# A change to a kernel

A Trainium2 kernel in raw Bass. Each change is traced through the code before it is run; then its result is given, and at the end why.

## The inputs

The reference program's inputs, by name, type and shape:

~~~text
L0_attn_x: float32 [2, 2048, 256]
L0_attn_Wq: float32 [256, 256]
L0_attn_bq: float32 [256]
L0_attn_Wk: float32 [256, 256]
L0_attn_bk: float32 [256]
L0_attn_Wv: float32 [256, 256]
L0_attn_bv: float32 [256]
L0_attn_Wo: float32 [256, 256]
L0_attn_bo: float32 [256]
L0_ffn_router_w: float32 [8, 256]
L0_ffn_w1: float32 [8, 256, 512]
L0_ffn_w2: float32 [8, 512, 256]
L1_attn_Wq: float32 [256, 256]
L1_attn_bq: float32 [256]
L1_attn_Wk: float32 [256, 256]
L1_attn_bk: float32 [256]
L1_attn_Wv: float32 [256, 256]
L1_attn_bv: float32 [256]
L1_attn_Wo: float32 [256, 256]
L1_attn_bo: float32 [256]
L1_ffn_Wg: float32 [8, 256]
L1_ffn_W1: float32 [8, 512, 256]
L1_ffn_W2: float32 [8, 256, 512]
L1_ffn_W3: float32 [8, 512, 256]
~~~

## The kernel

This version passes the check below. Parts that the changes do not touch are left out, as marked.

~~~python
import concourse.bass as bass
from concourse import mybir
from contextlib import ExitStack
F32 = mybir.dt.float32
BF16 = mybir.dt.bfloat16
F32R = mybir.dt.float32r
I32 = mybir.dt.int32
U32 = mybir.dt.uint32
ALU = mybir.AluOpType
ACT = mybir.ActivationFunctionType
AX = mybir.AxisListType.X
P = 128
N, D = 4096, 256
NB, L = 2, 2048
NT = N // P
BT = L // P
DC = D // P
E, H = 8, 512
HC = H // P
TOPK = 2
# ... lines 21 to 26 left out
ST0 = TOPK * N // P + E - 1
# ... lines 28 to 54 left out
def two_layers(nc, x, wqkv0, bq0, bkv0, wo0, bo0, rw0, w1_0, w2_0,
# ... lines 56 to 64 left out
    with ctx:
# ... lines 66 to 76 left out
        wo1_s = sb("wo1_s", [P, DC, D])
# ... lines 78 to 80 left out
        bv1_b = sb("bv1_b", [P, DC, P])
        bo0_s = sb("bo0_s", [P, D])
        bo1_s = sb("bo1_s", [P, D])
# ... lines 84 to 89 left out
        iota_t = sb("iota_t", [P, ST0])
        same_e = sb("same_expert", [P, P], BF16)
        earlier = sb("same_expert_earlier", [P, P], BF16)
# ... lines 93 to 102 left out
        xT_all = r3f[:, 0:DC * N].rearrange("p (c n) -> p c n", c=DC)
# ... lines 104 to 113 left out
        m_all = sb("m_all", [P, NB, 2, D])
# ... lines 115 to 118 left out
        def scratch(shape, dt=F32, reset=False):
# ... lines 120 to 131 left out
            elif len(shape) == 3:
                v = v.rearrange("p (a b c) -> p a b c", a=shape[0], b=shape[1])
            return v
        cosk_s, sink_s = scratch([BT * JR], reset=True), scratch([BT * 2 * JR])
# ... lines 136 to 147 left out
        base_f, headmask = scratch([ST0]), scratch([2, P // 2])
        top_v, top_i = scratch([NT, E]), scratch([NT, E]).bitcast(U32)
        base_i = scratch([ST0], I32)
# ... lines 151 to 153 left out
        past, past_d = scratch([E, ST0]), scratch([E, ST0])
# ... lines 155 to 165 left out
        y_id = sb("y_id", [P, ST0])
        slots0_v = slots0[:, :].rearrange("p (k t) -> p k t", k=TOPK)
        tile_r = sb("tile_r", [P, ST0], I32)
# ... lines 169 to 187 left out
        tile_e = sb("tile_e", [P, ST0], I32)
# ... lines 189 to 193 left out
        def work(shape, reset=False, split=False):
# ... lines 195 to 204 left out
            elif len(shape) == 3:
                v = v.rearrange("p (a b c) -> p a b c", a=shape[0], b=shape[1])
            elif len(shape) == 4:
                v = v.rearrange("p (a b c d) -> p a b c d", a=shape[0], b=shape[1], c=shape[2])
            return v
        bank = [ctx.enter_context(nc.psum_tensor(f"bank{i}", [P, 512], F32)) for i in range(4)]
        banks47 = ctx.enter_context(nc.psum_tensor("banks47", [P, 4, 512], F32))
# ... lines 212 to 238 left out
        sc0_out = [sem(f"rows_scattered_{i}") for i in range(NX - 4)]
        table_r = sem("tile_table_ready")
        top_de = sem("top_diff_and_exp")
        kvm_r, m_ps, m_sb = sem("ktv_masked"), sem("m_in_psum"), sem("m_ready")
        q_ps, q_sb, qprod, qrot = sem("q_in_psum"), sem("q_ready"), sem("q_products"), sem("q_rotated")
        tab_in, xq_in = x_in, [sem(f"x_tile_loaded_{i}") for i in range(4)]
        xq_r, ao_ps, ao_sb = sem("x_plus_bias_ready"), sem("attn0_in_psum"), sem("attn0_added")
        x1_out, x1_late = [sem(f"x1_stored_{i}") for i in range(4)], sem("last_x1_stored")
        xn1_out, xb1_out = sem2("xn1_stored"), sem2("xb1_stored")
        XB, ND = 4, 28
        T1 = 2 * ND
        NTR = ST0 - ND
        c_xg = work([XB, D], reset=True)
        c_xT = work([2, DC, P])
        c_r = work([2, H])
        c_w1 = rt[:, 0:2 * DC * H].rearrange("p (b c n) -> p b c n", b=2, c=DC)
        c_sq = work([2, H])
        c_y = work([XB, D])
        o = 2 * DC * H
        c_hi = rts[:, o:o + XB * H].rearrange("p (b c n) -> p b c n", b=XB, c=HC)
        o += XB * H
        c_lo = rts[:, o:o + XB * H].rearrange("p (b c n) -> p b c n", b=XB, c=HC)
        c_xhi = [wq1_hi[:, b, 0:2 * D].rearrange("p (c n) -> p c n", c=DC) for b in range(2)]
        c_xlo = [rws[:, XB * D:XB * D + 2 * D].rearrange("p (c n) -> p c n", c=DC), wq1_hi[:, :, 2 * D:3 * D]]
        c_w1hi, c_w1lo = (rts[:, k * DC * H:(k + 1) * DC * H].rearrange("p (c n) -> p c n", c=DC) for k in range(2))
        QB = 4
        q_tab = work([QB, 2, P])
        q_t = work([DC, P])
        q_x = work([4, DC, P])
        NE = NT - 16
        TB = (3, 0)
        NQ = NT // QT
        def q_banks(g):
            return (6, 7) if g == NQ - 1 else ((4, 5), (0, 7))[g % 2]
        zeros = rw[:, 6912 - D - 1:6912]
        zero_out = sem("zero_rows_stored")
        o_step = [1, 2] + [4 + (i * 65) // 24 for i in range(2, NE)]
        l_step = [max(0, k - 5) for k in o_step] + [46 + 3 * i // 2 for i in range(NT - NE)]
        QE = 6
        r_step = [0] * QE + [1 + (23 * (i - QE)) // 10 for i in range(QE, NT)]
        t_step = [max(i + 1, r_step[max(i - QB, 0)] + 8) if i >= 8 else i + 1 for i in range(NT)]
# ... lines 280 to 285 stand in the diff
            return xT_all[:, :, (i - NE) * P:(i - NE + 1) * P]
        w2_hi = r2s[:, :].rearrange("p (e n) -> p e n", e=E)
        xg_in = [sem(f"rows_loaded_{i}") for i in range(XB)]
        w1_r, cT_ps, cT_sb = sem("w1_copied"), sem("rows_T_in_psum"), sem("rows_T_ready")
        hT_ps, relu_sb, sq_r = sem("hT_in_psum"), sem("relu_ready"), sem("square_ready")
        hi_r, lo_c = sem("hidden_high_ready"), sem("hidden_low_ready")
        w2hi_r, w2lo_r = sem("w2_high_ready"), sem("w2_low_ready")
        y_ps, y_sb = sem("y_in_psum"), sem("y_ready")
        y_out = [sem(f"y_scattered_{i}") for i in range(XB)]
        sc0_out += y_out
        YO = 16 * TOPK * GT * NG // NX
        NU, DB = NT // 2, 4
        class Unit:
            def __init__(self, turn, k, width):
                self.turn, self.k, self.width = turn, k, width
                self.u, self.pair = width * turn + k, width // 2 * turn + k // 2
            def back(self, j):
                q = self.k - j
                return Unit(self.turn + q // self.width, q % self.width, self.width)
            def at_least(self, n):
                return not isinstance(self.turn, int) or self.u >= n
        d_x = work([DB, 2, D], reset=True)
        d_st, d_mv = work([2, 2, 6]), work([2, 2, 2])
        d_sd, d_rs, d_nm = work([2, 2]), work([2, 2]), work([2, 2])
        d_xb = work([2, 2, D])
        d_y = rt[:, 0:3 * L // 2].rearrange("p (b k i n) -> p b k i n", b=3, k=TOPK, i=2)
        d_xn = rt[:, 3 * L // 2:3 * L // 2 + 4 * D].rearrange("p (b i n) -> p b i n", b=2, i=2)
        d_hi, d_lo = (rts[:, o:o + 4 * D].rearrange("p (b c n) -> p b c n", b=2, c=DC)
                      for o in (3 * L // 2 + 4 * D, 3 * L // 2 + 8 * D))
        dy_in = [sem(f"expert_results_loaded_{i}") for i in range(3)]
        x1_r = sem("x1_complete")
        qk1_ps, qk1_sb, vs_ps, v1_sb = sem("qk1_in_psum"), sem("qk1_ready"), sem("values_scores_in_psum"), sem("v1_ready")
        xlo_d, sc_kept = sem("rows_T_low_ready"), sem("scores_kept")
        wq1_r, xb_r, bo1_ps = sem("wqkv1_split"), sem("bias_added_to_x1"), sem("bias_of_values_in_psum")
        NP = NH1 // 2
        e_y = work([4, D], reset=True)
        e_xb = work([2, D])
        e_o = work([2, D])
        e_oT = work([2, DC, P])
        e_pT = work([NP, P])
        work([44])
# ... lines 327 to 392 left out
        def _(sp):
# ... lines 394 to 418 left out
            for m in range(XP, NPR):
# ... lines 420 to 431 left out
                elif m == 12:
# ... lines 433 to 437 left out
            def load_late_const(k):
                if k == 0:
                    sp.wait_ge(q_ps, NQ)
                big = ((wqkv1_s[:, :, 0:3 * D], wqkv1.rearrange("(c p) n -> p c n", p=P)),
                       (wo1_s[:, :, :], wo1.rearrange("(c p) n -> p c n", p=P)),
                       (wqkv1_s[:, :, 3 * D:3 * D + E], wg1.rearrange("(c p) n -> p c n", p=P)),
                       (bqk1_s[:, :], bqk1[:, :]),
                       (bo1_s[:, :], bo1.partition_broadcast(P)))
                if k < len(big):
                    sp.dma_start(big[k][0], big[k][1]).then_inc(consts_b, 16)
                elif k < len(big) + 4:
# ... lines 449 to 466 left out
            def load_tables(i):
                if i >= QB:
                    sp.wait_ge(qprod, i - QB + 1)
                p0 = (i % BT) * P
                sp.dma_start(q_tab[:, i % QB, 0, :], cos_q[:, p0:p0 + P]).then_inc(tab_in[i % QB], 16)
                sp.dma_start(q_tab[:, i % QB, 1, :], sin_q[:, L + p0:L + p0 + P]).then_inc(tab_in[i % QB], 16)
            def load_xq(i):
                if i >= NE:
                    sp.wait_ge(ao_ps, i - NE + 1)
                elif i >= 4:
                    sp.wait_ge(x1_out[i % 4], 16 * (i // 4))
                sp.dma_start(x_tile(i), rows(x, i).rearrange("p (c n) -> p c n", c=DC)).then_inc(xq_in[i % 4], 16)
            def store_x1(i):
                sp.wait_ge(ao_sb, i + 1)
                sp.dma_start(rows(x1_d, i).rearrange("p (c n) -> p c n", c=DC), x_tile(i))\
                  .then_inc(x1_out[i % 4] if i < NE else x1_late, 16)
# ... lines 483 to 504 left out
            for t in range(XB, ST0 + 8):
                if t < ST0:
                    load_rows(t)
                while stored < NE and o_step[stored] + 5 <= t:
# ... lines 509 to 517 left out
            assert stored == NE
            def load_x1(u):
# ... lines 520 to 522 left out
                if 2 * u == NE:
                    sp.wait_ge(x1_late, 16 * (NT - NE))
# ... lines 525 to 540 left out
            for i in range(4):
                sp.wait_ge(x1_out[i], 16 * (NE // 4))
            sp.wait_ge(cT_ps, NTR)
            sp.wait_ge(sq_r, ST0)
            for u in range(DB):
                load_x1(u)
            for i in range(XB):
                sp.wait_ge(y_out[i], YO + 16 * len(range(i, ST0, XB)))
            for u in range(3):
                load_y(u)
            for i in range(NE, NT):
# ... lines 552 to 560 left out
            for u in range(NU):
                store_unit(u)
                if u + 3 < NU:
# ... lines 564 to 566 left out
                if u == NU - 2:
# ... lines 568 to 570 left out
            for par in range(2):
                sp.wait_ge(xn1_out[par], 16 * (NU // 2))
                sp.wait_ge(xb1_out[par], 16 * (NU // 2))
# ... lines 574 to 595 left out
            for u in range(2, NT // 2):
# ... lines 597 to 603 left out
                elif SR // 2 + 3 < u < SR // 2 + 6:
                    load_w13(Step(0, 0), [u - SR // 2 - 4])
                elif u == SR // 2 + 6:
# ... lines 607 to 622 left out
        def _(pe):
# ... lines 624 to 687 left out
            def rank(g):
                pe.wait_ge(hotb_r, g + 1)
                if g >= 1:
                    pe.wait_ge(slot_r, g)
                    pe.wait_ge(before_r, g)
                else:
                    pe.wait_ge(made, 3)
                out_r = bank[7][:, (g % 2) * GT * E:(g % 2 + 1) * GT * E]
                hb = hot_b[:, g % 2, :]
                pe.matmul(out_r, upper[:, :], hb, start=True, stop=False)
                pe.matmul(out_r, ones[:, :], span_e, start=False, stop=False)
                pe.matmul(out_r, ones[:, :], over_mid(n_before[:, g % 2, :], GT),
                          start=False, stop=False)
                for k in range(1, GT):
                    last = pe.matmul(out_r, ones[:, :], hot_pad[:, g % 2, (GT - 1 - k) * E:(2 * GT - 1 - k) * E],
                                     start=False, stop=k == GT - 1)
                last.then_inc(rank_ps, 1)
            def project(g):
                if g == 0:
                    pe.wait_ge(wkv_r, 4)
                    pe.wait_ge(v_sb, NPR)
                    pe.wait_ge(lg_sb, NPR)
                if g == 1:
                    pe.wait_ge(axlo_r, NPR)
                    pe.wait_ge(table_r, 1)
                hi, lo = xhi_all[:, :, g * QT * P:(g + 1) * QT * P], xlo_all[:, g, :, :]
                for r in range(DC):
                    if g == NQ - 1 and r == 0:
                        pe.wait_ge(kvm_r, NB)
                    elif g >= 2:
                        pe.wait_ge(q_sb, 2 * (g - 2) + r + 1)
                    n = 0
                    for c in range(DC):
                        for w, x in ((wq_hi, hi), (wq_hi, lo), (wq_lo, hi)):
                            last = pe.matmul(bank[q_banks(g)[r]][:, :], w[:, c, r * P:(r + 1) * P], x[:, c, :],
                                             start=n == 0, stop=n == 3 * DC - 1)
                            n += 1
                    if r == DC - 1:
                        last.then_inc(q_ps, 1)
            def attend(i):
# ... lines 728 to 737 stand in the diff
                pe.wait_ge(kvm_r, b + 1)
                if b == 0:
                    pe.wait_ge(k_sb, NPR)
                for r in range(2):
                    for g in range(2):
                        for c in range(2):
                            o = 64 * g + 32 * c
                            last = pe.matmul(bank[1 + b][o:o + 32, r * D:(r + 1) * D],
                                             kvm[b][64 * c:64 * c + 64, g, r * 32:(r + 1) * 32],
                                             wo0_s[64 * c:64 * c + 64, g, :], start=True, stop=True)
                last.then_inc(m_ps, 1)
            for m in range(NPR + 1):
                if m == 1:
                    biases(0)
                    values(0)
                if m < NPR:
                    transpose_pair(m)
                if m >= 2:
                    rank(m - 2)
                    biases(m - 1)
                    values(m - 1)
                if m >= 1:
                    keys(m - 1)
                if m >= 3:
                    key_value(m - 3)
            key_value(NPR - 2)
            rank(NPR - 1)
            pe.wait_ge(before_r, NG)
            total = bank[7][:, 2 * GT * E:2 * GT * E + E]
            pe.matmul(total, ones[:, :], span_e[:, 0:E], start=True, stop=False)
            pe.matmul(total, ones[:, :], n_before[:, NG % 2, :], start=False, stop=True).then_inc(rank_ps, 1)
            project(0)
            project(1)
            project(2)
            key_value(NPR - 1)
            def transpose_rows(g):
                tiles = (2 * g, 2 * g + 1) if g < ND else (g + ND,)
                for t in tiles:
                    pe.wait_ge(xg_in[t % XB], 32 * (t // XB) + 16)
                if g == 0:
# ... lines 778 to 819 left out
            def result0(t):
                if t == 0:
                    pe.wait_ge(table_r, 3)
                e2 = pe.value_load(tile_e[0:1, t:t + 1], min_val=0, max_val=E - 1)
                done = t | 1 if t < T1 else t
                pe.wait_ge(hi_r, done + 1)
                pe.wait_ge(lo_c, done + 1)
                if t == 0:
                    pe.wait_ge(q_sb, 2 * NQ)
                    pe.wait_ge(w2lo_r, E)
                    pe.wait_ge(kvm_r, NB)
                if t >= 2:
                    pe.wait_ge(y_sb, t - 1)
                n = 0
                for h, w, o in ((c_hi, w2_hi, 0), (c_lo, w2_hi, 0), (c_hi, r1s, DC * H)):
                    for c in range(HC):
                        last = pe.matmul(bank[6 + t % 2][:, 0:D], hidden_T(h, t, c),
                                         w[:, ds(e2, 1), o + c * D:o + (c + 1) * D],
                                         start=n == 0, stop=n == 3 * HC - 1)
                        n += 1
                last.then_inc(y_ps, 1)
            for g in range(3, NQ):
                if g == NQ - 1:
                    transpose_rows(0)
                project(g)
                if g - 3 in range(NB):
                    weigh_values(g - 3)
            for d in range(ND):
                transpose_rows(d + 1)
                hidden_pair(d)
                if d >= 1:
                    result0(2 * d - 2)
                    result0(2 * d - 1)
                for i in range(NE):
                    if o_step[i] in (2 * d + 1, 2 * d + 2):
                        attend(i)
            for t in range(T1, ST0 + 2):
                if t + 1 < ST0:
                    transpose_rows(group(t + 1))
                if t < ST0:
                    hidden0(t)
# ... lines 861 to 869 stand in the diff
                if v.at_least(2):
                    pe.wait_ge(xlo_d, ND + v.u - 1)
                par = v.k % 2
                for c in range(DC):
                    for i in range(2):
                        last = pe.transpose(bank[par][:, (2 * c + i) * P:(2 * c + i + 1) * P],
                                            d_xn[:, par, i, c * P:(c + 1) * P], ident[:, :])
                last.then_inc(aT_ps, 1)
            def queries_keys(v, halves=range(2), banks=(2, 3)):
                pe.wait_ge(xlo_d, ND + v.u + 1)
                for b in halves:
                    if v.at_least(1):
                        pe.wait_ge(qk1_sb, 4 * v.u + 2 * b - 2)
                    for j in (2 * b, 2 * b + 1):
                        k = 0
                        for c in range(DC):
                            for w, x in ((wq1_hi, d_hi), (wq1_hi, d_lo), (wq1_lo, d_hi)):
                                last = pe.matmul(bank[banks[b]][:, j % 2 * D:(j % 2 + 1) * D], w[:, c, j * P:(j + 1) * P],
                                                 x[:, v.k % 2, c, :], start=k == 0, stop=k == 3 * DC - 1)
                                k += 1
                    last.then_inc(qk1_ps, 1)
            def values_scores(v):
                if v.at_least(1):
                    pe.wait_ge(bo1_ps, 2)
                else:
                    pe.wait_ge(ao_sb, NT)
                if v.at_least(2):
                    pe.wait_ge(sc_kept, v.u - 1)
                par = v.k % 2
                for i in range(2):
                    k = 0
                    for c in range(DC):
                        for x, w in ((d_hi, wq1_hi), (d_lo, wq1_hi), (d_hi, wq1_lo)):
                            last = pe.matmul(bank[4 + par * 2 + i][:, 0:D + E], x[:, par, c, i * P:(i + 1) * P],
                                             w[:, c, 2 * D:3 * D + E], start=k == 0, stop=k == 3 * DC - 1)
                            k += 1
                last.then_inc(vs_ps, 1)
            def project_before(v):
                queries_keys(v.back(1))
                values_scores(v.back(1))
            for i in range(NE, NT):
# ... lines 911 to 919 stand in the diff
                for k in range(2):
                    transpose_unit(Unit(m, k, 2))
                    project_before(Unit(m, k, 2))
            last_u = Unit(NU // 2 - 1, 1, 2)
            pe.wait_ge(xlo_d, ND + NU)
            values_scores(last_u)
            queries_keys(last_u, [0])
            pe.wait_ge(sc_kept, NU)
            for h in range(2):
                last = pe.transpose(bank[0][:, h * P:(h + 1) * P], sc_by_h[:, h, :], ident[:, :])
            last.then_inc(rank1, 1)
            def count(s, r, bk):
                pe.wait_ge(part_r, 2 * s.t + r + 1)
                pe.matmul(bank[bk][:, D:D + 1], same_e[:, :], e_part[:, r:r + 1], start=True, stop=True).then_inc(cnt_ps, 1)
            def scores(s):
                if s.at_least(1):
                    pe.wait_ge(sub_r, s.t)
                else:
                    pe.wait_ge(v1_sb, NU)
                for j in range(2):
                    for b in range(2):
                        q = s.t * P + BLK * b
                        for g in range(4):
                            last = pe.matmul(banks47[BLK * b:BLK * b + BLK, g, BLK * j:BLK * j + BLK],
                                             qk_all[DK * g:DK * g + DK, j, q:q + BLK],
                                             qk_all[DK * g:DK * g + DK, DC + j, q:q + BLK],
                                             start=True, stop=True, tile_position=(DK * g, BLK * b))
                last.then_inc(s_ps, 1)
            def step_e(s, search=False, extra=None):
                if s.at_least(1) and in_range(s, NT):
                    scores(s)
                if s.at_least(1) and in_range(s.back(1), NT):
                    b = s.back(1)
                    pe.wait_ge(p_r, b.t + 1)
                    if b.at_least(1):
                        pe.wait_ge(pT_sb, b.t)
                    for g in range(NP):
                        last = pe.transpose(bank[0][:, g * P:(g + 1) * P],
                                            e_p[:, b.par, 2 * g:2 * g + 2, :], ident[:, :])
                    last.then_inc(pT_ps, 1)
                if search:
                    count(s, 0, 3)
                if s.at_least(3) and in_range(s.back(3), NT):
# ... lines 963 to 966 left out
                    for c in range(DC):
                        last = pe.matmul(bank[2][:, D:2 * D], e_oT[:, b.par, c, :], wo1_s[:, c, :],
# ... lines 969 to 1023 left out
            queries_keys(last_u, [1], (2, 1))
            arrive(pe)
            pe.wait_ge(qk1_sb, 4 * NU - 4)
# ... lines 1027 to 1045 left out
            def hidden(s, first=False, last_expert=False):
# ... lines 1047 to 1049 left out
                for hb in range(HC):
                    if hb >= 2 or s.at_least(1):
                        pe.wait_ge(h1_r, HC * s.t + hb - 1)
                    elif hb == 1:
# ... lines 1054 to 1108 left out
        def _(act):
# ... lines 1110 to 1149 left out
            def copy_q(g):
# ... lines 1151 to 1153 left out
                for r in range(DC):
                    act.activation(xT_all[:, r, g * QT * P:(g + 1) * QT * P], bank[q_banks(g)[r]][:, :], ACT.Identity,
# ... lines 1156 to 1208 left out
            for g in range(1, NQ - 1):
# ... lines 1210 to 1216 left out
                if g - 3 in range(NB):
                    b = g - 3
                    act.wait_ge(m_ps, b + 1)
                    act.activation(m_all[:, b, :, :], bank[1 + b][:, :].rearrange("p (r n) -> p r n", r=2), ACT.Copy)\
# ... lines 1221 to 1238 left out
            def copy_y(t):
# ... lines 1240 to 1242 left out
                act.activation(c_y[:, t % XB, :], bank[6 + t % 2][:, 0:D], ACT.Copy).then_inc(y_sb, 1)
# ... lines 1244 to 1265 left out
            for t in range(T1, ST0 + 3):
                if t + 1 < ST0:
                    copy_rows_T(t + 1)
                copy_y(t - 3)
                if t < ST0:
# ... lines 1271 to 1315 left out
            for k in range(DB):
                step_d(Unit(0, k, DB))
            with act.Fori(1, NU // DB) as m:
                for k in range(DB):
                    step_d(Unit(m, k, DB))
            step_d(Unit(NU // DB, 0, DB), more=False)
            last_u = Unit(NU // DB - 1, DB - 1, DB)
# ... lines 1323 to 1397 left out
            def step_f(s, e, more=True):
                for hb in range(HC):
# ... lines 1400 to 1405 left out
                    elif hb == DC:
# ... lines 1407 to 1430 left out
        def _(dve):
# ... lines 1432 to 1459 left out
            def rotate(m):
# ... lines 1461 to 1465 left out
                tb = 2 * m % BT
# ... lines 1467 to 1475 left out
            def rotate_add(m):
                marked()
                k4 = a_kr[:, m % 2, :].rearrange("p (j h n) -> p j h n", j=2, n=JR)[:, :, :, 0:JS]
                dve.tensor_tensor(k4, k4, k_t.rearrange("p j r h n -> p j (r h) n"), ALU.add).then_inc(krot, 1)
# ... lines 1480 to 1491 left out
            def choose(g):
# ... lines 1493 to 1503 left out
                dve.tensor_tensor(hot_b[:, g % 2, :], hot[:, g % 2, 0, :], hot[:, g % 2, 1, :], ALU.add).then_inc(hotb_r, 1)
                dve.wait_ge(hotb_r, g + 1)
                with nc.allow_low_precision(reason="counts up to 256 are exact in bfloat16"):
                    mark(dve.tensor_reduce(here, hot_b[:, g % 2, :].rearrange("p (t e) -> p e t", t=GT), AX, ALU.add))
# ... lines 1508 to 1511 left out
                    dve.tensor_tensor(n_before[:, (g + 1) % 2, :], n_before[:, g % 2, :], here, ALU.add).then_inc(before_r, 1)
            def place(g):
# ... lines 1514 to 1520 left out
                with nc.allow_low_precision(reason="slots are whole numbers"):
                    dve.tensor_reduce(slots0_v[:, :, GT * g:GT * (g + 1)],
                                      prod.rearrange("p (k t e) -> p k t e", k=TOPK, t=GT), AX, ALU.add).then_inc(slot_r, 1)
# ... lines 1524 to 1577 left out
            mark(dve.tensor_tensor(n_i[:, 0:E], bank[7][:, 2 * GT * E:2 * GT * E + E], upto, ALU.add))
# ... lines 1579 to 1587 left out
            link(dve.tensor_tensor_scan(pair_incl, one8[:, :], pair_n, 0.0, ALU.mult, ALU.add))
            link(dve.tensor_tensor(u2[:, 0:E], pair_n, pair_incl, ALU.subtract))
            link(dve.tensor_scalar(u2[:, 0:E], u2[:, 0:E], float(T1), 0.0, ALU.add, ALU.max))
# ... lines 1591 to 1593 left out
            link(dve.tensor_tensor_scan(s_incl, one8[:, :], d_one, float(T1), ALU.mult, ALU.add))
            link(dve.tensor_tensor(d_one, u2[:, 1:E + 1], n_f, ALU.subtract))
            link(dve.tensor_scalar(d_one, d_one, float(SPAN), None, ALU.add))
            link(dve.tensor_scalar(d_pair, pair_n, -1.0, float(SPAN), ALU.mult, ALU.add))
            for lo, hi, incl, d in ((0, T1, pair_incl, d_pair), (T1, ST0, s_incl, d_one)):
                link(dve.tensor_tensor(past[:, :, lo:hi], over_mid(iota_t[:, lo:hi], E), over_last(incl, hi - lo), ALU.is_ge))
                link(dve.tensor_tensor(past_d[:, :, lo:hi], past[:, :, lo:hi], over_last(d, hi - lo), ALU.mult))
            link(dve.tensor_reduce(base_f, past_d.rearrange("p e t -> p t e"), AX, ALU.add))
            link(dve.tensor_tensor(base_f, base_f, iota_t[:, :], ALU.add))
            link(dve.tensor_scalar(base_f[:, T1:ST0], base_f[:, T1:ST0], u2[:, 0:1], -float(T1), ALU.add, ALU.add))
            dve.tensor_scalar(tile_r[:, :], base_f, float(P), None, ALU.mult).then_inc(table_r, 1)
            link(dve.tensor_copy(base_i, base_f))
            link(dve.tensor_scalar(base_i, base_i, 6, None, ALU.logical_shift_right))
            link(dve.tensor_scalar(tile_e[:, :], base_i, float(E - 1), None, ALU.min))
            dve.sem_inc(table_r, 1)
            mask_kv(1)
            dve.wait_ge(top_m, NT)
            dve.tensor_tensor(top_v[:, :, 2], top_v[:, :, 1], top_v[:, :, 0], ALU.subtract).then_inc(top_de, 1)
            dve.wait_ge(top_de, 2)
            link(dve.tensor_scalar(top_w[:, 0, :], top_v[:, :, 3], 1.0, None, ALU.add))
            link(dve.reciprocal(top_w[:, 0, :], top_w[:, 0, :]))
            link(dve.tensor_tensor(top_w[:, 1, :], top_w[:, 0, :], top_v[:, :, 3], ALU.mult))
            def low_w1(d):
                e1 = dve.value_load(tile_e[0:1, 2 * d:2 * d + 1], min_val=0, max_val=E - 1)
                for c in range(DC):
                    dve.wait_ge(whi_r, DC * d + c + 1)
                    dve.tensor_tensor(c_w1lo[:, c, :].unsqueeze(1), r1[:, ds(e1, 1), c * H:(c + 1) * H],
                                      c_w1hi[:, c, :].unsqueeze(1).bitcast(F32), ALU.subtract).then_inc(w1_r, 1)
            def low_rows_T(d):
                dve.wait_ge(cT_sb, d + 1)
                dve.tensor_tensor(c_xlo[d % 2], bank[TB[d % 2]][:, :].rearrange("p (c n) -> p c n", c=DC),
                                  c_xhi[d % 2].bitcast(F32), ALU.subtract).then_inc(xlo_d, 1)
            def copy_w1(t):
                e1 = dve.value_load(tile_e[0:1, t:t + 1], min_val=0, max_val=E - 1)
                dve.wait_ge(hT_ps, max(T1, t - 1))
                dve.tensor_copy(c_w1[:, t % 2, :, :].rearrange("p c n -> p (c n)").unsqueeze(1),
                                r1[:, ds(e1, 1), 0:DC * H]).then_inc(w1_r, 1)
            def square0(t):
                dve.wait_ge(relu_sb, t + 1)
                if t >= 2:
                    dve.wait_ge(hi_r, t - 1)
                    dve.wait_ge(lo_c, t - 1)
                dve.tensor_tensor(c_sq[:, t % 2, :], c_r[:, t % 2, :], c_r[:, t % 2, :], ALU.mult).then_inc(sq_r, 1)
            def low0(t):
                dve.wait_ge(hi_r, t + 1)
                if t >= XB:
                    dve.wait_ge(y_ps, (t - XB | 1 if t - XB < T1 else t - XB) + 1)
                dve.tensor_tensor(c_lo[:, t % XB, :, :].rearrange("p c n -> p (c n)"), c_sq[:, t % 2, :],
                                  c_hi[:, t % XB, :, :].rearrange("p c n -> p (c n)").bitcast(F32),
                                  ALU.subtract).then_inc(lo_c, 1)
# ... lines 1644 to 1650 stand in the diff
                low_w2_0(e)
            low_w1(0)
            low_w2_0(E - 3)
            low_rows_T(0)
            for d in range(ND):
                if d == 0:
                    dve.wait_ge(q_ps, NQ)
                if d + 1 < ND:
                    low_rows_T(d + 1)
                if d == 0:
                    low_w2_0(E - 2)
                for i in range(NE):
                    if o_step[i] in (2 * d - 1, 2 * d):
                        add_attention(i)
                square0(2 * d)
                if d + 1 < ND:
                    low_w1(d + 1)
                else:
                    copy_w1(T1)
                    copy_w1(T1 + 1)
                if d == 0:
                    square0(1)
                    low_w2_0(E - 1)
                low0(2 * d)
                low0(2 * d + 1)
            for t in range(T1, ST0 + 1):
                if T1 + 1 <= t < ST0 - 1:
                    copy_w1(t + 1)
                if t > T1:
                    low0(t - 1)
                if t < ST0:
                    square0(t)
                if t == T1 + 6:
                    dve.wait_ge(wq1_r, 1)
                    dve.tensor_tensor(wq1_lo[:, :, :], wqkv1_s[:, :, :], wq1_hi[:, :, :].bitcast(F32), ALU.subtract)\
                       .then_inc(wq1_r, 1)
                    dve.tensor_copy(bv1_b[:, :, :], over_last(bv1_c[:, :], P)).then_inc(wq1_r, 1)
            def combine(u, i):
                t = 2 * u + i
                dve.wait_ge(xg_in[u % 4], 32 * len(range(u % 4, ST0, XB)) + 16 * (u // 4))
                dve.wait_ge(dy_in[u % 3], 32 * (u // 3 + 1))
                x_t, y_t = d_x[:, u % DB, i, :], d_y[:, u % 3, :, i, :]
                mark(dve.scalar_tensor_tensor(x_t, y_t[:, 0, :], top_w[:, 0, t:t + 1], x_t, ALU.mult, ALU.add))
                marked()
                dve.scalar_tensor_tensor(x_t, y_t[:, 1, :], top_w[:, 1, t:t + 1], x_t, ALU.mult, ALU.add).then_inc(x1_r, 1)
                dve.wait_ge(x1_r, t + 1)
                mark(dve.bn_stats(d_st[:, u % 2, i, :], x_t))
            def moments_unit(u):
                marked()
                if u >= 2:
                    dve.wait_ge(nm_r, NPR + u - 1)
                    dve.wait_ge(std_r, NT + u - 1)
                for i in range(2):
                    dve.bn_aggr(d_mv[:, u % 2, i, :], d_st[:, u % 2, i, :]).then_inc(mom_r, 1)
            def scale_unit(u):
                dve.wait_ge(std_r, NT + u + 1)
                if u >= 2:
                    dve.wait_ge(xn_r, NT + 2 * (u - 1))
                dve.reciprocal(d_rs[:, u % 2, :], d_sd[:, u % 2, :]).then_inc(rs_r, 1)
                dve.wait_ge(rs_r, NT + u + 1)
                dve.wait_ge(mom_r, NT + 2 * (u + 1))
                dve.scalar_tensor_tensor(d_nm[:, u % 2, :], d_mv[:, u % 2, :, 0], -1.0, d_rs[:, u % 2, :],
                                         ALU.mult, ALU.mult).then_inc(nm_r, 1)
            def low_xT(u):
                dve.wait_ge(aT_sb, NT + u + 1)
                if u >= 2:
                    dve.wait_ge(vs_ps, u - 1)
                dve.tensor_tensor(d_lo[:, u % 2, :, :], bank[u % 2][:, :].rearrange("p (c n) -> p c n", c=DC),
                                  d_hi[:, u % 2, :, :].bitcast(F32), ALU.subtract).then_inc(xlo_d, 1)
            for i in range(NE, NT):
# ... lines 1721 to 1736 stand in the diff
                    moments_unit(u)
                    scale_unit(u)
                if u >= 1:
                    low_xT(u - 1)
            dve.tensor_copy(bit_f[:, 1:NT], bit_i[:, 1:NT])
            dve.memset(bit_f[:, 0:1], -1.0)
            link(dve.memset(thr[:, :], 0))
            dve.sem_inc(thr_r, 1)
            arrive(dve)
            def judge(r):
                dve.wait_ge(cnt_ps, r + 1)
                link(dve.tensor_scalar(missed[:, :], bank[3][:, D:D + 1], CAP - 0.5, bit_f[:, ds(r, 1)],
                                       ALU.is_lt, ALU.mult))
                dve.scalar_tensor_tensor(thr[:, :], thr[:, :], bit_i[:, ds(r + 1, 1)], missed[:, :],
                                         ALU.bitwise_xor, ALU.bitwise_xor).then_inc(thr_r, 1)
            def propose(r, half):
                dve.wait_ge(thr_r, r + 1)
                with nc.allow_low_precision(reason="counts up to 256 are exact in bfloat16"):
                    dve.tensor_scalar(e_cmp, s_T, thr[:, :].bitcast(F32), None, ALU.is_ge, ALU.add,
                                      accum_out=e_part[:, half:half + 1]).then_inc(part_r, 1)
            def step_e(s, search=False, last=False, between=None):
                if in_range(s, NT):
                    dve.wait_ge(s_ps, s.t + 1)
                    sv = banks47[:, :, 0:P].rearrange("p g (j k) -> p g j k", j=2)
                    mark(dve.tensor_reduce(e_mx.rearrange("p (g j) -> p g j", g=4), sv, AX, ALU.max))
                    if search:
                        judge(2 * s.t)
                    if VS <= s.back(2).t < VP:
                        b = s.back(2)
                        dve.wait_ge(av_sb, b.t - VS + 1)
                        if b.at_least(2):
                            dve.wait_ge(o_sb, b.t - 1)
                        dve.reciprocal(e_rc[:, b.par, :].unsqueeze(2), e_av[:, b.par, :, DK:VC]).then_inc(rc_r, 1)
                    if search:
                        propose(2 * s.t + 1, 1)
                    marked()
                    if s.at_least(2):
                        dve.wait_ge(pT_ps, s.t - 1)
                    dve.tensor_tensor(e_p[:, s.par, :, :].rearrange("p (g j) k -> p g j k", g=4), sv,
                                      over_last(e_mx, BLK).rearrange("p (g j) k -> p g j k", g=4),
                                      ALU.subtract).then_inc(sub_r, 1)
                if YS <= s.back(3).t < YP:
# ... lines 1779 to 1782 left out
                    dve.tensor_tensor(e_y[:, b.t % 4, :], bank[2][:, D:2 * D], e_xb[:, b.par, :], ALU.add).then_inc(y1_sb, 1)
# ... lines 1784 to 1813 left out
            def mark_selected(s):
# ... lines 1815 to 1818 left out
                for k in range(2):
                    last = dve.tensor_tensor_scan(s_in[k], s_ex[0], s_both[:, k, :], 0.0, ALU.mult, ALU.add)
# ... lines 1821 to 1826 left out
            def rank_selected(s):
                dve.wait_ge(rank1, 4)
                dve.tensor_copy(s_off, bank[3][:, 0:2])
                link(dve.tensor_scalar(s_need, bank[3][:, 2:3], -1.0, float(CAP), ALU.mult, ALU.add))
                dve.sem_inc(rank1, 1)
                dve.scalar_tensor_tensor(s_in[0], s_in[0], s_off[:, 0:1], s_both[:, 0, :], ALU.add, ALU.subtract)
                link(dve.scalar_tensor_tensor(s_in[1], s_in[1], s_off[:, 1:2], s_both[:, 1, :], ALU.add, ALU.subtract))
                dve.scalar_tensor_tensor(s_ex[0], s_in[1], s_need, s_both[:, 1, :], ALU.is_lt, ALU.mult)
                link(dve.scalar_tensor_tensor(s_ex[1], s_in[1], s_need, s_in[0], ALU.min, ALU.add))
                link(dve.tensor_tensor(s_ex[0], s_ex[0], s_both[:, 0, :], ALU.add))
                dve.scalar_tensor_tensor(s_in[0], s_ex[1], -BIG, s_ex[0], ALU.add, ALU.mult).then_inc(rank1, 1)
            def split_rank(s):
# ... lines 1839 to 1843 left out
                link(dve.tensor_scalar(s_ri[0].rearrange("p (e h m) -> p h e m", e=E, h=2),
                                       pos.rearrange("p (h e m) -> p h e m", h=2, e=E), BIG, None, ALU.add))
                dve.sem_inc(rank1, 1)
                dve.tensor_reduce(s_zp, s_exp, AX, ALU.add).then_inc(rank1, 1)
# ... lines 1848 to 1877 left out
            def slots_to_rows():
# ... lines 1879 to 1881 left out
                for g in range(4):
                    pq = slice(32 * g, 32 * g + 32)
                    last = dve.scalar_tensor_tensor(s_id[pq, :, :], s_iv[pq, :, 1, g, :], float(P), s_iv[pq, :, 0, g, :],
                                                    ALU.mult, ALU.add)
# ... lines 1886 to 1931 left out
            def step_f(s, e, more=True):
                for hb in range(HC):
# ... lines 1934 to 1940 left out
                    elif hb == DC:
# ... lines 1942 to 1966 left out
        def _(pool):
# ... lines 1968 to 1987 left out
            pool.iota(iota_t[:, :], pattern=[[1, ST0]], base=0, channel_multiplier=0, allow_small_or_imprecise_dtypes=True)
# ... lines 1989 to 2048 left out
            def rotate_q(i):
# ... lines 2050 to 2053 left out
                q = xT_all[:, :, i * P:(i + 1) * P]
# ... lines 2055 to 2058 left out
                pool.tensor_tensor(q[:, 1, :], q[:, 1, :], q_t[:, 0, :], ALU.add).then_inc(qrot, 1)
            def add_bias(i):
                pool.wait_ge(xq_in[i % 4], 16 * (i // 4 + 1))
                pool.tensor_tensor(x_tile(i), x_tile(i), bo0_s[:, :].rearrange("p (c n) -> p c n", c=DC), ALU.add)\
                    .then_inc(xq_r, 1)
            def scatter_y(t):
                pool.wait_ge(y_sb, t + 1)
# ... lines 2066 to 2072 left out
            for t in range(ST0 + 4):
# ... lines 2074 to 2090 left out
            pool.wait_ge(bo1_ps, 2)
            for u in range(NU):
# ... lines 2093 to 2095 left out
                pool.tensor_tensor(d_xb[:, u % 2, :, :], d_x[:, u % DB, :, :], over_mid(bo1_s[:, :], 2), ALU.add).then_inc(xb_r, 1)
                if u >= NU - 3 and u < NU - 1:
                    clear_v(u - NU + 3)
# ... lines 2099 to 2104 left out
            def add_x(s):
                pool.wait_ge(xbl[s.par], 16 * (s.half + 1))
                pool.wait_ge(y1_sb, s.t + 1)
                pool.tensor_tensor(e_y[:, s.t % 4, :], e_y[:, s.t % 4, :], e_xb[:, s.par, :], ALU.add).then_inc(fin_r, 1)
# ... lines 2109 to 2131 left out
            for t in range(2, NT + 3):
# ... lines 2133 to 2146 left out
                elif t == NT:
                    gather1(Step(0, 1), 1, range(2, TE))
            def scatter1(s, e):
# ... lines 2150 to 2154 left out
                for i in range(TE):
                    pool.wait_ge(fy_sb, TE * s.t + i + 1)
                    pool.indirect_dma_start(out[:, :], bass.IndirectOffsetOnAxis(idx1[:, e * TE + i:e * TE + i + 1], 0),
                                            f_y[s.par][:, i, :], None, bounds_check=last_row, oob_is_err=False,
                                            compute_op=ALU.add).then_inc(fy_out, 16)
# ... lines 2160 to 2165 left out
def kernel(**inputs):
# ... lines 2167 to 2180 left out
    cos_k = cos.reshape(BT, P, JR).transpose(1, 0, 2).reshape(P, BT * JR)
    sin_k = signed.reshape(BT, P, 2, JR).transpose(1, 0, 2, 3).reshape(P, BT * 2 * JR)
# ... lines 2183 to 2208 left out
~~~

## The check

Each version is built for the chip and then run in the instruction-level simulator with its race detector on. The run must end, and the outputs must be finite and agree with the reference within bounds. A version can fail by a data race, a semaphore race, a deadlock, NaN or inf, wrong values, a read of memory that it has not written, or a refusal by the build. The simulator fills memory that was never written with NaN and refuses most reads of bytes that still belong to an earlier tile.

## Change 1, to the kernel above

~~~diff
--- before.py
+++ after.py
@@ -280,6 +280,12 @@
         b_step = [-1 if k < 3 else max(1, k - 3) for k in o_step] + [max(o_step[-1] - 2, k) for k in l_step[NE:]]
         def group(t):
             return t // 2 if t < T1 else t - ND
+        LATE_BANKS = (4, 5, 6, 7, 3, 2)
+        AS = len(LATE_BANKS)
+        def ao_place(i):
+            if i < NE:
+                return bank[4 + i % 2][:, 0:D]
+            return bank[LATE_BANKS[(i - NE) % AS]][:, 0:D]
         def x_tile(i):
             if i < NE:
                 return q_x[:, i % 4, :, :]
@@ -728,10 +734,14 @@
                 pe.wait_ge(qrot, i + 1)
                 if i == 0:
                     pe.wait_ge(m_sb, NB)
-                if i >= 2:
+                if 2 <= i < NE:
                     pe.wait_ge(ao_sb, i - 1)
+                elif i >= NE:
+                    pe.wait_ge(ao_sb, max(NE, i - AS + 1))
+                if i == NE + 2:
+                    pe.wait_ge(y_sb, ST0)
                 for r in range(DC):
-                    last = pe.matmul(bank[4 + i % 2][:, 0:D], xT_all[:, r, i * P:(i + 1) * P], m_all[:, i // BT, r, :],
+                    last = pe.matmul(ao_place(i), xT_all[:, r, i * P:(i + 1) * P], m_all[:, i // BT, r, :],
                                      start=r == 0, stop=r == DC - 1)
                 last.then_inc(ao_ps, 1)
             def weigh_values(b):
@@ -861,9 +871,8 @@
                 result0(t - 2)
             def bias_of_values():
                 pe.wait_ge(wq1_r, 3)
-                pe.wait_ge(y_sb, ST0)
                 for c in range(DC):
-                    last = pe.matmul(bank[7][:, 0:D], bv1_b[:, c, :], wo1_s[:, c, :], start=c == 0, stop=c == DC - 1)
+                    last = pe.matmul(bank[1][:, 0:D], bv1_b[:, c, :], wo1_s[:, c, :], start=c == 0, stop=c == DC - 1)
                 last.then_inc(bo1_ps, 1)
             def transpose_unit(v):
                 pe.wait_ge(xn_r, NT + 2 * (v.u + 1))
@@ -911,9 +920,13 @@
                 attend(i)
                 if i == NE:
                     bias_of_values()
-                elif i == NT - 3:
-                    transpose_unit(Unit(0, 0, 2))
-            for u in (1, 2, 3):
+            transpose_unit(Unit(0, 0, 2))
+            pe.wait_ge(ao_sb, NE + 2 * AS)
+            queries_keys(Unit(0, 0, 2))
+            pe.wait_ge(bo1_ps, 2)
+            transpose_unit(Unit(0, 1, 2))
+            values_scores(Unit(0, 0, 2))
+            for u in (2, 3):
                 transpose_unit(Unit(u // 2, u % 2, 2))
                 project_before(Unit(u // 2, u % 2, 2))
             with pe.Fori(2, NU // 2) as m:
@@ -1644,7 +1657,7 @@
             def add_attention(i):
                 dve.wait_ge(ao_ps, i + 1)
                 dve.wait_ge(xq_r, i + 1)
-                dve.tensor_tensor(x_tile(i), bank[4 + i % 2][:, 0:D].rearrange("p (c n) -> p c n", c=DC), x_tile(i),
+                dve.tensor_tensor(x_tile(i), ao_place(i).rearrange("p (c n) -> p c n", c=DC), x_tile(i),
                                   ALU.add).then_inc(ao_sb, 1)
             dve.drain().then_inc(table_r, 1)
             for e in range(E - 3):
@@ -1721,16 +1734,22 @@
                 add_attention(i)
                 if i == NE + 1:
                     dve.wait_ge(bo1_ps, 1)
-                    dve.tensor_tensor(bo1_s[:, :], bo1_s[:, :], bank[7][:, 0:D], ALU.add).then_inc(bo1_ps, 1)
-                elif i in (NE + 8, NE + 9):
-                    combine(0, i - NE - 8)
-                elif i in (NE + 10, NE + 13):
-                    moments_unit((i - NE) // 13)
-                elif i in (NE + 11, NE + 14):
-                    scale_unit((i - NE) // 14)
-                if i in (NE + 11, NE + 12):
-                    combine(1, i - NE - 11)
-            for u in range(NU + 1):
+                    dve.tensor_tensor(bo1_s[:, :], bo1_s[:, :], bank[1][:, 0:D], ALU.add).then_inc(bo1_ps, 1)
+                elif i == NE + 8:
+                    combine(0, 0)
+                    combine(0, 1)
+                    moments_unit(0)
+                elif i == NE + 9:
+                    scale_unit(0)
+                elif i == NE + 11:
+                    combine(1, 0)
+                elif i == NE + 12:
+                    low_xT(0)
+                    combine(1, 1)
+                    moments_unit(1)
+                elif i == NE + 13:
+                    scale_unit(1)
+            for u in range(2, NU + 1):
                 if 2 <= u < NU:
                     combine(u, 0)
                     combine(u, 1)
~~~

### Trace

**Step 1. The hunks in order.**
- Helpers: `LATE_BANKS = (4, 5, 6, 7, 3, 2)`, `AS` = 6, and `ao_place(i)`, which gives bank 4+i%2 below NE and the rotation from NE on.
- `attend`: new waits on `ao_sb`, a wait on `y_sb` at NE+2, and output into `ao_place(i)`.
- `bias_of_values`: bank 7 becomes bank 1, and the `y_sb` wait goes.
- PE prologue of phase d: T(0) moves behind all attends. The order becomes T(0), QK(0), T(1), VS(0), with waits `ao_sb >= NE + 2*AS` and `bo1_ps >= 2`.
- `add_attention`: reads `ao_place(i)`.
- DVE late loop: bank 1 for the bias. Combine, moments, scale and `low_xT(0)` are re-placed, and the final loop starts at 2.

**Step 2. Constants.** NT = 32, NE = 16, ST0 = 64+7 = 71, ND = 28, T1 = 56, NU = 16. QT = 4 follows from a 512-column bank, so NQ = 8. Late banks by tile are 16:4, 17:5, 18:6, 19:7, 20:3, 21:2, 22:4, 23:5, 24:6, 25:7, 26:3, 27:2, 28:4, 29:5, 30:6, 31:7.

**Step 3. Is a late bank rewritten before DVE has read it?** The wait is `max(NE, i - AS + 1)`. For i = 16 it is 16, so adds 14 and 15 have released banks 4 and 5. For i = 22 it is 17, so add 16 has read bank 4. For i = 27 it is 22, so add 21 has read bank 2. For i = 31 it is 26, so add 25 has read bank 7. Each count equals the last reader's index plus one, so reuse within the rotation is ordered.

**Step 4. First use of banks 6 and 7.** `copy_y(t)` reads `bank[6 + t % 2]` and increments `y_sb`. Its last call in the printed loop is t-3 = 70, which gives 71. `attend(18)` waits `y_sb >= ST0`, that is 71, before bank 6 is written. Bank 7 follows on the same in-order PE queue.

**Step 5. First use of banks 3 and 2.** Row transposes use `TB = (3, 0)`, and the last group is 70-28 = 42, which falls on bank 3. Is its copy finished before `attend(20)`? `result0(70)` waits `hi_r >= 71` and `lo_c >= 71`. The hidden value of tile 70 depends on relu, on hT, and on the copied rows. The bodies of `hidden0` and `copy_rows_T` are left out, but `result0` cannot start before the chain relu, `square0` (waits `relu_sb`), high part has run for tile 70. Attends follow it on PE, so the rows and hT banks are drained.

**Step 6. Bank 1 for the bias.** The removed `y_sb` wait guarded bank 7, which this matmul no longer touches. Bank 1's hT readers are closed by the same `hi_r >= 71`. The m_all copy from bank 1 is earlier still, since `attend(0)` waits `m_sb`. DVE waits `bo1_ps >= 1`, reads bank 1 and raises the count to 2. `transpose_unit(Unit(0, 1, 2))`, the next writer of bank 1, stands behind `pe.wait_ge(bo1_ps, 2)`. The wait `wq1_r >= 3` still covers `bv1_b`, and PSUM is read once by that DVE instruction, which is legal.

**Step 7. Banks 2 and 3 for QK(0).** Tiles 26 and 27 were their last late users. `pe.wait_ge(ao_sb, NE + 2 * AS)` is 28, so adds 0 to 27 are complete. The exact count holds.

**Step 8. Banks 4 to 7 for values.** VS(0) writes banks 4 and 5, last used by tiles 28 and 29. Its else branch waits `ao_sb >= NT`, that is 32. VS(1) writes banks 6 and 7 (tiles 30 and 31) later on the same queue, so the same wait covers it.

**Step 9. Does the late DVE loop deadlock with PE?** At i = 24 DVE does combine(0,0), combine(0,1) and moments(0). At 25 it does scale(0), at 27 combine(1,0), and at 28 `low_xT(0)`, combine(1,1) and moments(1). At 29 it does scale(1). `low_xT(0)` waits `aT_sb >= 33`, so it needs T(0), which is behind `attend(31)`. `attend(31)` needs only `ao_sb >= 26`, reached before DVE blocks at 28. T(0) needs `xn_r >= 34`, which needs scale(0) at i = 25. That half has no cycle.

**Step 10. The scalar engine's part of it.** After the change `low_xT(0)` precedes moments(1) and scale(1), where earlier it followed both. If `step_d` took std or xn of unit 1 before copying the transpose of unit 0, ScalarE would wait for moments(1) while DVE waited for `aT_sb`, a cycle. The body of `step_d` is left out. The printed calls, `step_d` for 0 to 15 and then one with `more=False`, do not fix the position of that copy. If a step ends with its own unit's copy, or starts with the previous unit's, there is no cycle. No printed line establishes the deadlock, so it remains the main risk.

**Step 11. After `low_xT(0)`.** `queries_keys` waits `xlo_d >= ND + 1` = 29. DVE then finishes moments(1), adds 29, and scales unit 1, with no wait on QK. T(1) waits `xn_r >= 36`, reachable after scale(1). VS(0) waits for 32 adds, and tiles 29 to 31 are already in PSUM. Unit 0's QK result may now exist before adds 30 and 31. Its destination columns are 0 to 255, if `qk_all` shares space with `xT_all`, while tiles 30 and 31 lie at columns 1792 to 2047. Whether they do is in omitted lines, but nothing visible collides.

**Step 12. DVE counts and same-engine hazards.** The final loop from u = 2 runs `low_xT(1)` first, then up to 15, so `xlo_d` still ends at ND+NU. Units 0 and 1 each have two combines, one moments and one scale. `moments_unit` begins with `marked()`, and it follows the second `bn_stats` mark in both units. `scale_unit` waits `std_r`, `rs_r` and `mom_r` explicitly. The Trainium skill's Vector page says that a same-engine read after write needs a semaphore; these have one.

**Step 13. Operands over reused SBUF.** `d_lo` unit 0 overlays `c_lo`. The write waits `aT_sb`, which follows T(0) on PE, which follows `result0(70)`. The accumulation groups are two matmuls each, alone in their bank, with start on the first. The Trainium skill's PSUM page makes banks the safe unit against collisions, and the PE and DVE accesses here keep to that by waits.

**Step 14. Weighing.** No fault follows from the printed lines. The riskiest new access is QK(0) writing banks 2 and 3 while late adds are still running; it is closed by `pe.wait_ge(ao_sb, NE + 2 * AS)`. The remaining doubt is the hidden order in `step_d`, which would show as a deadlock. The forecast is that the version passes.

Verdict before the run: it passes the check (chance of passing: 66 in 100).

### Result

The version passed the check. It also gave the right result on a Trainium2 chip.

## Why change 1 passed

A near version failed with a data race:

~~~text
PsumBankConflict: PSUM bank conflict (core 0): DVE READ(banks47) and the earlier PE WRITE(banks47) both use PSUM bank 4, partitions 0-31, and nothing orders them: the earlier instruction is PE instruction #2594 and engine DVE is only synchronized with PE instructions through #2590.
Prior Instruction I-9798 :  PE Matmult out=[dt.float32@banks47_set+256:[[2048, 128], [1, 256]]] in=[dt.float32@m_all_set+768:[[1024, 128], [1, 256]], dt.float32@r3_set+6272:[[8576, 128], [1, 128]]] start_tensor_calc=False stop_tensor_calc=True tile_size=(128, 128) tile_position=(0, 0)  update:S[attn0_in_psum]++1
[cut]
~~~

From that version to this one:

~~~diff
--- before.py
+++ after.py
@@ -281,10 +281,10 @@
         def group(t):
             return t // 2 if t < T1 else t - ND
-        AS = 8
+        LATE_BANKS = (4, 5, 6, 7, 3, 2)
+        AS = len(LATE_BANKS)
         def ao_place(i):
             if i < NE:
                 return bank[4 + i % 2][:, 0:D]
-            j = (i - NE) % AS
-            return bank[4 + j // 2][:, j % 2 * D:(j % 2 + 1) * D]
+            return bank[LATE_BANKS[(i - NE) % AS]][:, 0:D]
         def x_tile(i):
             if i < NE:
@@ -739,5 +739,5 @@
                 elif i >= NE:
                     pe.wait_ge(ao_sb, max(NE, i - AS + 1))
-                if i == NE + 4:
+                if i == NE + 2:
                     pe.wait_ge(y_sb, ST0)
                 for r in range(DC):
@@ -873,5 +873,5 @@
                 pe.wait_ge(wq1_r, 3)
                 for c in range(DC):
-                    last = pe.matmul(bank[2][:, 0:D], bv1_b[:, c, :], wo1_s[:, c, :], start=c == 0, stop=c == DC - 1)
+                    last = pe.matmul(bank[1][:, 0:D], bv1_b[:, c, :], wo1_s[:, c, :], start=c == 0, stop=c == DC - 1)
                 last.then_inc(bo1_ps, 1)
             def transpose_unit(v):
@@ -922,6 +922,7 @@
                     bias_of_values()
             transpose_unit(Unit(0, 0, 2))
+            pe.wait_ge(ao_sb, NE + 2 * AS)
+            queries_keys(Unit(0, 0, 2))
             pe.wait_ge(bo1_ps, 2)
-            queries_keys(Unit(0, 0, 2))
             transpose_unit(Unit(0, 1, 2))
             values_scores(Unit(0, 0, 2))
@@ -1734,5 +1735,5 @@
                 if i == NE + 1:
                     dve.wait_ge(bo1_ps, 1)
-                    dve.tensor_tensor(bo1_s[:, :], bo1_s[:, :], bank[2][:, 0:D], ALU.add).then_inc(bo1_ps, 1)
+                    dve.tensor_tensor(bo1_s[:, :], bo1_s[:, :], bank[1][:, 0:D], ALU.add).then_inc(bo1_ps, 1)
                 elif i == NE + 8:
                     combine(0, 0)
~~~

The easiest place to break was reading one late tile while PE writes the next. `add_attention(i)` waits `ao_ps` only up to i+1, and `attend(i)` waits `ao_sb` only up to `max(NE, i - AS + 1)`. PE may therefore run up to six tiles ahead. That is sound only if tiles in flight lie in different banks. `return bank[LATE_BANKS[(i - NE) % AS]][:, 0:D]` ensures it: tile 16 has bank 4, tile 17 bank 5, and bank 4 returns at tile 22, after add 16.

The near version had `AS = 8` and `bank[4 + j // 2]` with two halves per bank. Its named write is column 256 of bank 4. `m_all_set+768` is b=1, r=1, and `r3_set+6272` is 4096+17·128, so this is tile 17. The DVE read is likely tile 16 in the other half. Its wait covers PE through #2590. The two bias matmuls and tile 17's two then lead to #2594. Columns were disjoint, but the bank was shared.

The rule, from the message and the Trainium skill's PSUM page, is that two engines must be ordered per bank and quadrant, not per address.

Banks 2 and 3 then pass to the moved `queries_keys` behind `pe.wait_ge(ao_sb, NE + 2 * AS)`, a count of 28, which covers tiles 26 and 27.

The trace in hindsight. The forecast was right. Step 3 decided it, with steps 7 and 8 for the hand-over to later bank users; their counts 17, 22, 26, 28 and 32 recount correctly. Step 13 is false in "The accumulation groups are two matmuls each, alone in their bank": that holds for `attend` and the bias, but the moved `queries_keys` and `values_scores` groups have 3*DC = 6, and `queries_keys` puts two groups in each bank. Steps 5 and 6 lean on left-out row-transpose and hT code, step 10 on the unseen `step_d`, and step 11 on a guessed overlay of `qk_all` and `xT_all`. The pass settles step 10's deadlock doubt; the simulator's race detector reported nothing on the overlay, and the chip run gave the right result.

To carry over. When a PSUM rotation is deepened so that PE runs ahead of a DVE reader, check that all tiles in flight sit in different banks, not merely different columns. Then match each bank's next user to a wait that counts its last reader.
